# A change to a kernel

A Trainium2 kernel in raw Bass. Each change is traced through the code before it is run; then its result is given, and at the end why.

## The inputs

From the reference program:

~~~python
kernel_name = 'mk_early_fusion_embed_d1_tok_img768_r4_b86a06'
~~~

The reference program's inputs, by name, type and shape:

~~~text
x: float32 [8, 3, 112, 112]
x_txt: int32 [8, 512]
L0_tok_W_proj: float32 [192, 768]
L0_tok_b_proj: float32 [192]
L0_tok_gamma: float32 [192]
L0_tok_beta: float32 [192]
L0_txt_emb: float32 [8000, 192]
L0_txt_Wq: float32 [4, 192, 192]
L0_txt_bq: float32 [4, 192]
L0_txt_Wk: float32 [4, 192, 192]
L0_txt_bk: float32 [4, 192]
L0_txt_Wv: float32 [4, 192, 192]
L0_txt_bv: float32 [4, 192]
L0_txt_Wo: float32 [4, 192, 192]
L0_txt_bo: float32 [4, 192]
L0_txt_g1: float32 [4, 192]
L0_txt_bn1: float32 [4, 192]
L0_txt_W1: float32 [4, 192, 768]
L0_txt_bw1: float32 [4, 768]
L0_txt_W2: float32 [4, 768, 192]
L0_txt_bw2: float32 [4, 192]
L0_txt_g2: float32 [4, 192]
L0_txt_bn2: float32 [4, 192]
L0_attn_W_qkv: float32 [2304, 192]
L0_attn_scale: float32 [12]
L0_attn_W_out: float32 [192, 768]
L0_attn_b_out: float32 [192]
L0_ffn_gate_w: float32 [192, 8]
L0_ffn_w_up: float32 [8, 192, 768]
L0_ffn_b_up: float32 [8, 768]
L0_ffn_w_down: float32 [8, 768, 192]
L0_ffn_b_down: float32 [8, 192]
~~~

## The kernel

This version passes the check below. Parts that the changes do not touch are left out, as marked.

~~~python
import numpy as np
import concourse.bass as bass
from concourse import mybir
from contextlib import ExitStack
F32 = mybir.dt.float32
F32R = mybir.dt.float32r
BF16 = mybir.dt.bfloat16
I32 = mybir.dt.int32
U32 = mybir.dt.uint32
ALU = mybir.AluOpType
ACT = mybir.ActivationFunctionType
AX = mybir.AxisListType.X
B, IMG, TXT, D = 8, 49, 512, 192
N = IMG + TXT
P = 128
KC = 96
EPS = 1e-5
LAYERS, H1, DK = 4, 12, 16
FF = 768
H2, DH = 12, 64
EXPERTS = 8
VOCAB = 8000
BIG = 987654321.0
BASE = 16
def rsqrt_steps(nc, g, tick, rstd, mv, var_eps, half, pool, count):
    g.sem_inc(tick, 1)
# ... lines 27 to 126 stand in the diff
    for i, step in enumerate(main):
        out.append(step)
# ... lines 129 to 142 left out
    def value(self, turn, name, step, turns_back=0):
# ... lines 144 to 152 left out
        before = order[j - RING]
        name = "dve" if before[0] in self.on_dve else "act"
        return name, self.value(turn, name, before, turns_back=1 if j < RING else 0)
# ... lines 156 to 161 left out
        for i, step in enumerate(every):
# ... lines 163 to 165 left out
        free, used, opened, self.buffer, self.before = list(free), {}, {}, {}, {}
        self.free_at_start = None
        for i, step in enumerate(every):
# ... lines 169 to 189 left out
        before = [i for i in self.where.get(step, []) if i < now + self.skip]
# ... lines 191 to 203 left out
def half_steps(s, without=""):
# ... lines 205 to 214 left out
    for k in ORDER:
        step = next(left[k])
# ... lines 217 to 222 left out
        if step[0] == "ln" and step[2] == 2 and "r" not in without:
            out.append(("res", o))
    return out
def stream(s, wanted):
    return [x for x in half_steps(s, "".join(k for k in "epmjhfrw" if k not in wanted))]
def last_part(step):
# ... lines 229 to 235 stand in the diff
CLOSE = stream(0, "hf")
def added(name, step):
# ... lines 238 to 244 stand in the diff
    return int(kind in {"mm": JOBS + ("pv",), "act": ON_ACT, "dve": ON_DVE}[name] and last_part(step))
class Encoder:
# ... lines 247 to 250 left out
        return None if step[0] not in JOBS else step[:-1] if step[0] in PARTS else step
    closes = staticmethod(last_part)
def encoder_phase(nc, dram, tokens):
    TURNS = LAYERS * B // 2
    start = {n: BASE for n in Encoder.names}
    R_AHEAD = Region(Encoder, [], AHEAD, start, -1, range(RING))
    R_FIRST = Region(Encoder, AHEAD, FIRST, R_AHEAD.end(), 0, range(RING))
# ... lines 258 to 264 left out
    with ExitStack() as ctx:
        sb = lambda n, s, d=F32: ctx.enter_context(nc.sbuf_tensor(n, s, d))
        sem = lambda n: ctx.enter_context(nc.semaphore(n))
        two = lambda n, s, d=F32: [sb(f"{n}{i}", s, d) for i in range(2)]
        ident = sb("ident", [P, P])
        raw = {"wqk": sb("wqk", [P, 2, 2 * D]), "w1": sb("w1", [P, 2, FF])}
        wqk, w1 = ([sb(f"{n}_{part}", raw[n].shape, F32R) for part in ("hi", "lo")] for n in ("wqk", "w1"))
# ... lines 272 to 277 left out
        rows = sb("enc_rows", [P, 6, D])
        h_in = two("h_in", [P, 4, D])
        res = two("res", [P, 4, D])
# ... lines 281 to 287 left out
        vals = two("vals", [P, 4, H1, 32])
        mx = two("mx", [P, 4, H1])
        probs = two("probs", [P, 4, 2, TXT])
        o_raw = sb("o_raw", [P, 3, TXT])
        inv = sb("inv", [P, 4, H1])
# ... lines 293 to 295 left out
        h1 = sb("h1", [P, 4, D])
        h1T_hi = sb("h1T_hi", [P, 2, TXT], F32R)
        h1T_lo = sb("h1T_lo", [P, TXT], F32R)
        relu = sb("relu", [P, 6, TXT])
        y = o = sb("y", [P, 4, D])
        yn = sb("yn", [P, 4, D])
        h_out = sb("h_out", [P, 4, D])
        stats = sb("stats", [P, 4, 6])
        mv = sb("mv", [P, 4, 2])
        rstd = sb("rstd", [P, 4])
        var_eps = sb("var_eps", [P, 4])
        half = sb("half", [P, 4])
        ring = [ctx.enter_context(nc.psum_tensor(f"ring{i}", [P, 2, 512], F32)) for i in range(RING)]
        acc = [ctx.enter_context(nc.psum_tensor(f"acc{i}", [P, 512], F32)) for i in range(2)]
        qk_dram = [nc.dram_tensor(f"qk_scratch{s}", [2, 2 * D, TXT], F32, kind="Internal").ap() for s in range(2)]
        fixed_in, mm, act, dve, ln, pool = (sem(n) for n in ("fixed_in", "mm", "act", "dve", "ln", "pool"))
        wx_in, wo_in, b1_in, w2_in, bo_in, norm1_in, norm2_in = (
            sem(n) for n in ("wx_in", "wo_in", "b1_in", "w2_in", "bo_in", "norm1_in", "norm2_in"))
        raw_in = {"wqk": sem("wqk_in"), "w1": sem("w1_in")}
        h_loaded, res_in, spilled, max_in, stored = ([sem(f"{n}{s}") for s in range(2)] for n in
                                                     ("h_loaded", "res_in", "spilled", "max_in", "stored"))
        stacked = [[sem(f"stacked{s}_{g}") for g in range(3)] for s in range(2)]
        ones_set, tick = sem("ones_set"), sem("tick")
        h_dram = tokens[0:B * N, :].rearrange("(b n) d -> b n d", n=N)[:, IMG:N, :].rearrange(
            "b (i p) d -> b p i d", p=P)
        sems = {"mm": mm, "act": act, "dve": dve, "ln": ln, "pool": pool}
        def per_turn(R, it, each, more):
            return it * each + (R.turn0 * each + more)
        def await_step(engine, R, it, name, step, now):
            value = R.done(it, name, step, now)
# ... lines 326 to 331 stand in the diff
            pe.wait_ge(fixed_in, 16)
            pe.wait_ge(ones_set, 1)
            def product(out, w, cols, hi, lo):
                w_hi, w_lo = w
                for n, (a, c, x) in enumerate(((w_hi, 0, hi[:, 0, :]), (w_hi, 0, lo[:, :]), (w_lo, 0, hi[:, 0, :]),
                                               (w_hi, 1, hi[:, 1, :]), (w_lo, 1, hi[:, 1, :]))):
                    last = nc.tensor.matmul(out, a[:, c, cols], x, start=(n == 0), stop=(n == 4))
                return last
# ... lines 340 to 346 stand in the diff
                        freed = R.freed(it, now)
                        if freed:
                            pe.wait_ge(sems[freed[0]], freed[1])
                    if kind == "tx":
                        pe.wait_ge(h_loaded[s], 16 if R is R_AHEAD else per_turn(R, it, 16, 32))
# ... lines 352 to 458 left out
        def _(sc):
            def steps(R, it):
                for now, step in enumerate(R.steps):
# ... lines 462 to 464 left out
                    if kind == "ev":
                        g = step[2]
# ... lines 467 to 472 stand in the diff
                    sc.wait_ge(mm, R.done(it, "mm", step, now + 1))
                    if kind == "ot":
                        nc.scalar.activation(oT[:, :, :], buf[0:KC, :, :], ACT.Copy).then_inc(act, 1)
                    elif kind == "tx":
# ... lines 477 to 484 left out
                    elif kind == "maxt":
# ... lines 486 to 488 left out
                        for r in range(2):
                            p0 = 64 * r + 3 * DK
# ... lines 491 to 516 left out
        def _(v):
            def steps(R, it):
                at = [R.sums["ln"][R.skip]]
# ... lines 520 to 526 left out
                def moments():
                    for i in range(4):
                        last = nc.vector.bn_stats(stats[:, i, :], y[:, i, :])
                        if i < 3:
                            last.then_inc(ln, 1)
                            at[0] += 1
                    link(last)
                    v.sem_inc(tick, 1)
                    for i in range(4):
                        nc.vector.bn_aggr(mv[:, i, :], stats[:, i, :]).then_inc(ln, 1)
# ... lines 537 to 542 stand in the diff
                            nc.vector.tensor_scalar(yn[:, i, :], y[:, i, :], mv[:, i, 0:1], rstd[:, i:i + 1],
                                                    ALU.subtract, ALU.mult).then_inc(ln, 1)
                            at[0] += 1
# ... lines 546 to 548 left out
                    if kind == "qk":
                        m = step[2]
                        v.wait_ge(act, R.done(it, "act", step, now + 1))
                        nc.vector.scalar_tensor_tensor(qk_lo[:, m, :], buf[:, 0, :], bqk[:, m:m + 1],
                                                       qk_hi[:, m, :].bitcast(F32), ALU.add, ALU.subtract).then_inc(dve, 1)
                        continue
                    if kind == "ft":
                        v.wait_ge(act, R.done(it, "act", step, now + 1))
                        nc.vector.tensor_tensor(h1T_lo[:, :], buf[:, 0, :], h1T_hi[:, 0, :].bitcast(F32), ALU.subtract)
                        nc.vector.tensor_tensor(h1T_hi[D - P:P, 1, :], buf[0:D - P, 1, :], h1T_hi[0:D - P, 1, :].bitcast(F32),
                                                ALU.subtract).then_inc(dve, 1)
                        continue
# ... lines 561 to 566 stand in the diff
                                                heads[:, :, :, 0:DK],
                                                inv[:, 2 * a:2 * a + 2, :].rearrange("p a (h d) -> p a h d", d=1).to_broadcast([P, 2, H1, DK]),
                                                ALU.mult).then_inc(dve, 1)
# ... lines 570 to 579 left out
                    elif kind in ("wo", "f2"):
                        await_step(v, R, it, "pool", ("res", s) if kind == "wo" else ("ln", s, 1), now)
                        r = res[s]
                        v.wait_ge(ln, ln_value())
                        link_y = nc.vector.tensor_tensor(y[:, :, :].rearrange("p (a b) d -> p a (b d)", a=2), buf[:, :, 0:2 * D],
                                                         r[:, :, :].rearrange("p (a b) d -> p a (b d)", a=2), ALU.add)
                        link_y.then_inc(dve, 1)
# ... lines 587 to 604 stand in the diff
                steps(R_LOOP, it)
            for R in (R_FINAL, R_CLOSE):
                steps(R, 0)
        @block.gpsimd
        def _(g):
            def lane(name):
                return {"bo": 0, "g1": 1, "bn1": 2, "bw2": 3, "g2": 4, "bn2": 5}[name]
            wide = lambda name: rows[:, lane(name):lane(name) + 1, :].to_broadcast([P, 4, D])
            def steps(R, it):
                for now, step in enumerate(R.steps):
# ... lines 615 to 632 stand in the diff
                        g.sem_inc(tick, 1)
                        nc.gpsimd.tensor_copy(hT_hi[:, :, :], hT[:, :, :]).then_inc(pool, 1)
                        g.wait_ge(pool, at + 1)
                        nc.gpsimd.tensor_tensor(hT_lo[:, :], hT[:, 0, :], hT_hi[:, 0, :].bitcast(F32), ALU.subtract).then_inc(pool, 1)
                        g.wait_ge(pool, at + 2)
                        nc.gpsimd.tensor_tensor(hT_hi[D - P:P, 1, :], hT[0:D - P, 1, :], hT_hi[0:D - P, 1, :].bitcast(F32),
                                                ALU.subtract).then_inc(pool, 1)
# ... lines 640 to 649 left out
                    elif kind == "ln":
# ... lines 651 to 656 left out
                        at = R.done(it, "pool", step, now + 1) - (3 if which == 1 else 2)
                        nc.gpsimd.tensor_tensor(out[:, :, :], yn[:, :, :], wide("g1" if which == 1 else "g2"),
                                                ALU.mult).then_inc(pool, 1)
                        g.wait_ge(pool, at + 1)
                        nc.gpsimd.tensor_tensor(out[:, :, :], out[:, :, :], wide("bn1" if which == 1 else "bn2"),
                                                ALU.add).then_inc(pool, 1)
# ... lines 663 to 670 stand in the diff
                steps(R_LOOP, it)
            for R in (R_FINAL, R_CLOSE):
                steps(R, 0)
        @block.sync
        def _(sp):
# ... lines 676 to 681 left out
            def load_project_weights(layer):
                rows_192(wv, dram["wv"][layer], wx_in)
                sp.dma_start(bqk[:, :], dram["bqk"][layer]).then_inc(wx_in, 16)
                sp.dma_start(bv[:, :], dram["bv2"][layer].partition_broadcast(P)).then_inc(wx_in, 16)
            def load_raw(name, layer):
                rows_192(raw[name], dram[name][layer], raw_in[name])
# ... lines 688 to 708 left out
            def stack(R, it, s, g, now):
# ... lines 710 to 713 left out
                for r in range(2):
                    for st, first, parts in ((q_st, 0, (0, 1, 0)), (k_st, D, (0, 0, 1))):
                        for c, part in enumerate(parts):
                            src = qk_dram[s][part][first:first + D, :].rearrange("(t r d) n -> r d t n", r=2, d=DK)
                            p0 = 64 * r + DK * c
# ... lines 719 to 723 left out
            def steps(R, it):
# ... lines 725 to 728 left out
                for now, step in enumerate(R.steps, 1):
                    s = step[1]
                    if step in (("exp", 0, 0, 1), ("exp", 1, 0, 1)):
                        if R is not R_FIRST:
                            store(R, it, s, (turn + 3) % 4 * 2 + s, now)
                        if s == 0 and R is not R_FINAL:
                            await_step(sp, R, it, "dve", ("v", 1, 1), now)
                            sp.sem_inc(tick, 1)
                            load_project_weights((turn + 1) // 4)
                            await_step(sp, R, it, "pool", ("split", "wqk"), now)
                            sp.sem_inc(tick, 1)
                            load_raw("wqk", (turn + 2) // 4 % LAYERS)
                        if s == 1 and R is not R_FIRST:
# ... lines 742 to 752 stand in the diff
                            sp.wait_ge(stored[s], per_turn(R, it, 16, 0))
                            sp.sem_inc(tick, 1)
                        sp.dma_start(h_in[s][:, :, :], h_dram[(turn + 2) % 4 * 2 + s]).then_inc(h_loaded[s], 16)
                    if step == ("f2", s, 3) and R is not R_CLOSE and not (R is R_FINAL and s == 0):
                        await_step(sp, R, it, "dve", step, now)
                        sp.sem_inc(tick, 1)
                        sp.dma_start(res[s][:, :, :], h_dram[(turn + 1 - s) % 4 * 2 + s]).then_inc(res_in[s], 16)
# ... lines 760 to 770 left out
                    if step == ("f2", 1, 3) and R is not R_CLOSE:
# ... lines 772 to 774 left out
                        if R is not R_FINAL:
                            await_step(sp, R, it, "pool", ("split", "w1"), now)
                            sp.sem_inc(tick, 1)
                            load_raw("w1", (turn + 1) // 4)
                    if step == ("exp", 1, 0, 3) and R is not R_FINAL:
                        await_step(sp, R, it, "pool", ("res", 1), now)
                        sp.sem_inc(tick, 1)
                        load_rows((turn + 1) // 4, 0, 1, bo_in)
# ... lines 783 to 788 stand in the diff
                        if at == now:
# ... lines 790 to 809 stand in the diff
                steps(R_LOOP, it)
# ... lines 811 to 813 left out
            for s in range(2):
                sp.wait_ge(stored[s], 16 * TURNS + 16)
                sp.wait_ge(h_loaded[s], 16 * (TURNS + 1))
# ... lines 817 to 821 left out
TILES = [(i, min(P, N - P * i)) for i in range((N + P - 1) // P)]
# ... lines 823 to 848 left out
A_AHEAD = ([("ln", 0), ("ln", 1), ("t", 0), ("t", 1)] + [("qk", c, h) for h in (0, 2) for c in "qk"]
           + [x for h in range(GH) for i, _ in TILES for x in (("max", h, i), ("sum", h, i))] + [("lse", 0), ("maxt", 0)])
A_FIRST = batch_steps(["w"])
# ... lines 852 to 865 left out
        kind = step[0]
# ... lines 867 to 870 left out
        return int(kind in {"mm": Attention.on_pe + ("pv",), "act": ("t", "sum", "lse", "maxt", "exp"),
                            "dve": ("qk", "v", "max", "lse", "maxt", "take", "wo")}[name])
# ... lines 873 to 879 left out
    R_AHEAD = Region(Attention, [], A_AHEAD, start, -1, range(RING))
    R_FIRST = Region(Attention, A_AHEAD, A_FIRST, R_AHEAD.end(), 0, range(RING))
# ... lines 882 to 889 left out
        sb = lambda n, s, d=F32: ctx.enter_context(nc.sbuf_tensor(n, s, d))
        sem = lambda n: ctx.enter_context(nc.semaphore("a_" + n))
# ... lines 892 to 894 left out
        wqk = sb("a_wqk", [KC, 2, 2 * H2 * DH])
# ... lines 896 to 907 left out
        vals = sb("a_vals", [P, 5, H2, DH])
# ... lines 909 to 912 left out
        probs = [sb(f"a_probs{i}", [P, 2, N]) for i in range(5)]
        oT = sb("a_oT", [P, 6, N])
        stats = sb("a_stats", [P, 5, 6])
        mv = sb("a_mv", [P, 5, 2])
        rstd = sb("a_rstd", [P, 5])
        var_eps = sb("a_var_eps", [P, 5])
        half = sb("a_half", [P, 5])
        ring = [ctx.enter_context(nc.psum_tensor(f"a_ring{i}", [P, 2, 512], F32)) for i in range(RING)]
        acc = ctx.enter_context(nc.psum_tensor("a_acc", [P, 2, 512], F32))
        fixed_in, ready, loaded, loaded_again, mm, act, dve, ln, pool, stored = (sem(n) for n in (
            "fixed_in", "ready", "loaded", "loaded_again", "mm", "act", "dve", "ln", "pool", "stored"))
        placed = [sem(f"placed{p}") for p in range(PAIRS)]
        max_in = [sem(f"max_in{g}") for g in range(GROUPS)]
        rst, pool_res, tick = sem("rst"), sem("pool_res"), sem("tick")
        sems = {"mm": mm, "act": act, "dve": dve, "pool": pool}
        def per_batch(R, it, each, more):
            return it * each + (R.turn0 * each + more)
        def await_step(engine, R, it, name, step, now):
            value = R.done(it, name, step, now)
            if value is not None:
                engine.wait_ge(sems[name], value)
        def next_batch(R, h):
            return 1 if h < GH else 0
        block = ctx.enter_context(nc.Block())
# ... lines 937 to 1265 left out
GT = 12
BLOCK = 2 * P
NBLOCKS = (2 * B * N + EXPERTS * (BLOCK - 1)) // BLOCK
PLACES = 4
# ... lines 1270 to 1275 left out
        sb = lambda n, s, d=F32: ctx.enter_context(nc.sbuf_tensor(n, s, d))
        sem = lambda n: ctx.enter_context(nc.semaphore("r_" + n))
# ... lines 1278 to 1284 left out
        stats = sb("r_stats", [P, GT, 6])
        mv = sb("r_mv", [P, GT, 2])
        rstd = sb("r_rstd", [P, GT])
        var_eps = sb("r_var_eps", [P, GT])
        half = sb("r_half", [P, GT])
        ps_t = ctx.enter_context(nc.psum_tensor("r_ps_t", [P, 2, GT * P], F32))
        ps_g = ctx.enter_context(nc.psum_tensor("r_ps_g", [P, 512], F32))
        fixed_in, zeroed, padded, filled, loaded, ln, rst, mm_t, mm_g, xt_done, lg_done, kept, tick = (
            sem(n) for n in ("fixed_in", "zeroed", "padded", "filled", "loaded", "ln", "rst", "mm_t", "mm_g", "xt", "lg",
                             "kept", "tick"))
        rows = lambda t, k: t[:, :].rearrange("(g i p) d -> g p i d", p=P, i=GT)[k]
        block = ctx.enter_context(nc.Block())
        @block.sync
        def _(sp):
            sp.dma_start(ident[:, :], dram["ident"]).then_inc(fixed_in, 16)
            sp.dma_start(gate_w[:, :, :], dram["gate_w"]).then_inc(fixed_in, 16)
            sp.wait_ge(zeroed, 1)
            sp.dma_start(fused[B * N:P * T_ALL, :], zeros[0:P - R_LAST, 0, :]).then_inc(padded, 16)
            sp.wait_ge(padded, 16)
            with sp.Fori(0, turns) as it:
                sp.wait_ge(ln, it * (3 * GT) + BASE)
                sp.dma_start(h[:, :, :], rows(fused, it)).then_inc(loaded, 16)
                sp.wait_ge(ln, it * (3 * GT) + (BASE + 3 * GT))
                sp.dma_start(rows(normed, it), xn[:, :, :]).then_inc(kept, 16)
                sp.wait_ge(lg_done, it + (BASE + 1))
                sp.dma_start(rows(logits_dram, it), logits[:, :, :]).then_inc(kept, 16)
            sp.wait_ge(kept, 32 * turns + BASE)
            sp.wait_ge(filled, 16)
        @block.gpsimd
        def _(g):
            nc.gpsimd.memset(half[:, :], -0.5)
            with g.Fori(0, turns) as it:
                g.wait_ge(ln, it * (3 * GT) + (BASE + 2 * GT))
                rsqrt_steps(nc, g, tick, rstd[:, :], mv[:, :, 1], var_eps[:, :], half[:, :], rst, it * 2 + 1)
        @block.tensor
        def _(pe):
            pe.wait_ge(fixed_in, 32)
            with pe.Fori(0, turns) as it:
                pe.wait_ge(ln, it * (3 * GT) + (BASE + 3 * GT))
                pe.wait_ge(xt_done, it + BASE)
                for c in range(2):
                    for i in range(GT):
                        last = nc.tensor.transpose(ps_t[0:KC, c, P * i:P * i + P], xn[:, i, KC * c:KC * c + KC], ident[:, :])
                last.then_inc(mm_t, 1)
                pe.wait_ge(xt_done, it + (BASE + 1))
                pe.wait_ge(lg_done, it + BASE)
                for i in range(GT):
                    for c in range(2):
                        last = nc.tensor.matmul(ps_g[:, EXPERTS * i:EXPERTS * i + EXPERTS], xT[:, c, P * i:P * i + P],
                                                gate_w[:, c, :], start=(c == 0), stop=(c == 1))
                last.then_inc(mm_g, 1)
        @block.scalar
        def _(sc):
            sc.wait_ge(zeroed, 1)
            sc.dma_start(slots_in[:, :].rearrange("(p n) d -> p n d", p=P),
                         zeros[:, :, :].to_broadcast([P, NBLOCKS * BLOCK // P, D])).then_inc(filled, 16)
            with sc.Fori(0, turns) as it:
                sc.wait_ge(mm_t, it + 1)
                nc.scalar.activation(xT[:, :, :], ps_t[0:KC, :, :], ACT.Copy).then_inc(xt_done, 1)
        @block.vector
        def _(v):
            nc.vector.memset(zeros[:, :, :], 0.0).then_inc(zeroed, 1)
            for s in (ln, xt_done, lg_done, kept):
                v.sem_inc(s, BASE)
            with v.Fori(0, turns) as it:
                v.wait_ge(loaded, it * 16 + 16)
                for i in range(GT):
                    nc.vector.bn_stats(stats[:, i, :], h[:, i, :]).then_inc(ln, 1)
                v.wait_ge(ln, it * (3 * GT) + (BASE + GT))
                v.sem_inc(tick, 1)
                for i in range(GT):
                    nc.vector.bn_aggr(mv[:, i, :], stats[:, i, :]).then_inc(ln, 1)
                v.wait_ge(rst, it * 2 + 2)
                v.wait_ge(kept, it * 32 + BASE)
                for i in range(GT):
                    nc.vector.tensor_scalar(xn[:, i, :], h[:, i, :], mv[:, i, 0:1], rstd[:, i:i + 1],
                                            ALU.subtract, ALU.mult).then_inc(ln, 1)
                v.wait_ge(mm_g, it + 1)
                nc.vector.tensor_copy(logits[:, :, :].rearrange("p i e -> p (i e)"), ps_g[:, 0:GT * EXPERTS]).then_inc(lg_done, 1)
def place_phase(nc, dram, logits_dram, normed, slots_in, expert_rows, weight, slot):
    E, T = EXPERTS, T_ALL
    with ExitStack() as ctx:
        sb = lambda n, s, d=F32: ctx.enter_context(nc.sbuf_tensor(n, s, d))
        sem = lambda n: ctx.enter_context(nc.semaphore("p_" + n))
# ... lines 1369 to 1378 left out
        before = sb("p_before", [P, P])
# ... lines 1380 to 1399 left out
        ps = [ctx.enter_context(nc.psum_tensor(f"p_ps{k}", [P, 512], F32)) for k in range(2)]
        fixed_in, lg_in, xn_in, done, exp_done, mm, kept, scattered = (
            sem(n) for n in ("fixed_in", "lg_in", "xn_in", "done", "exp", "mm", "kept", "scattered"))
        block = ctx.enter_context(nc.Block())
# ... lines 1404 to 1481 left out
            link(nc.vector.tensor_copy(rows_i[:, :, :].rearrange("p n k -> p k n"), rows_f[:, :, :]), "rows")
        @block.sync
        def _(sp):
            sp.dma_start(logits[:, :, :], logits_dram[:, :].rearrange("(t p) e -> p t e", p=P)).then_inc(lg_in, 16)
            for dst, src in ((valid[:, :], dram["valid"]), (before[:, :], dram["before"]), (lane[:, :], dram["lane"]),
                             (levels[:, :], dram["levels"].partition_broadcast(P)),
                             (numbers[:, :], dram["numbers"].partition_broadcast(P)),
                             (upto[:, :, :], dram["upto"].partition_broadcast(P))):
                sp.dma_start(dst, src).then_inc(fixed_in, 16)
            sp.dma_start(xn[:, :, :], normed[:, :].rearrange("(t p) d -> p t d", p=P)).then_inc(xn_in, 16)
            sp.wait_ge(done, progress["rows"])
            sp.dma_start(expert_rows[:, :].rearrange("(n p) k -> p n k", p=P), rows_i[:, :, :]).then_inc(kept, 16)
            sp.wait_ge(kept, 16)
        @block.scalar
        def _(sc):
            sc.wait_ge(done, progress["shifted"])
            nc.scalar.activation(ex[:, :, :], logits[:, :, :], ACT.Exp).then_inc(exp_done, 1)
        @block.tensor
        def _(pe):
            pe.wait_ge(fixed_in, 96)
            pe.wait_ge(done, progress["selected"])
            rhs = sel[:, :, :].rearrange("p t e -> p (t e)")
            nc.tensor.matmul(ps[0][:, 0:T * E], before[:, :], rhs, start=True, stop=True)
            nc.tensor.matmul(ps[1][:, 0:T * E], ones[:, :], rhs, start=True, stop=True).then_inc(mm, 1)
        @block.gpsimd
        def _(g):
            g.wait_ge(xn_in, 16)
            g.wait_ge(done, progress["slots"])
            for i in range(T):
                r = P if i < T - 1 else R_LAST
                for k in range(2):
                    g.indirect_dma_start(slots_in, bass.IndirectOffsetOnAxis(ap=slot[0:r, k, i:i + 1], axis=0),
                                         xn[0:r, i, :], None).then_inc(scattered, 16)
            g.wait_ge(scattered, 32 * T)
BUFFERS = 6
# ... lines 1517 to 1527 left out
M_AHEAD = [("hi", 0, 0), ("hi", 0, 1), ("lo", 0, 0), ("hi", 0, 2), ("lo", 0, 1), ("t", 0)]
M_FIRST = blocks_turn(["last"])
# ... lines 1530 to 1536 left out
        return step if step[0] in ("t", "up", "down") else None
# ... lines 1538 to 1547 left out
    R_AHEAD = Region(Blocks, [], M_AHEAD, start, -1, range(BUFFERS))
    R_FIRST = Region(Blocks, M_AHEAD, M_FIRST, R_AHEAD.end(), 0, range(BUFFERS))
# ... lines 1550 to 1557 left out
        sb = lambda n, s, d=F32: ctx.enter_context(nc.sbuf_tensor(n, s, d))
        each = lambda n, s, d=F32: [sb(f"m_{n}{b}", s, d) for b in range(PLACES)]
        sem = lambda n: ctx.enter_context(nc.semaphore("m_" + n))
# ... lines 1561 to 1575 left out
        fixed_in, mm, act, dve, tick = (sem(n) for n in ("fixed_in", "mm", "act", "dve", "tick"))
        which_in, gathered, x_in, stored = ([sem(f"{n}{b}") for b in range(PLACES)] for n in ("which_in", "gathered", "x_in", "stored"))
        sems = {"mm": mm, "act": act, "dve": dve}
        block = ctx.enter_context(nc.Block())
        of_block = lambda t, n: t[:, :].rearrange("(n i p) d -> n p i d", p=P, i=2)[n]
        def per_turn(R, it, each, more):
            return it * each + (R.turn0 * each + more)
        def await_step(engine, R, it, name, step, now):
            value = R.done(it, name, step, now)
            if value is not None:
                engine.wait_ge(sems[name], value)
# ... lines 1587 to 1615 left out
        def _(g):
            rows_768 = dram["wup_rows"].rearrange("r (c f) -> (r c) f", c=2)
            with g.Fori(0, turns) as it:
                for b in range(PLACES):
                    g.wait_ge(which_in[b], it * 16 + 16)
                    g.sem_inc(tick, 1)
                    for dst, table, k, r in ((wup[b][:, 0, :], rows_768, 0, P), (wup[b][0:LOW, 1, :], rows_768, 1, LOW),
                                             (bup[b][:, :], dram["bup_rows"], 2, P),
                                             (wdown[b][:, :, :].rearrange("p k d -> p (k d)"), dram["wdown_rows"], 2, P),
                                             (bdown[b][:, :], dram["bdown"], 3, P)):
                        g.indirect_dma_start(dst, None, table,
                                             bass.IndirectOffsetOnAxis(ap=which[b][0:r, k:k + 1], axis=0)).then_inc(gathered[b], 16)
# ... lines 1628 to 1728 left out
def combine_phase(nc, fused, slots_out, weight, slot, out_dram):
    T, CH = T_ALL, 6
    chunks = T // CH
    with ExitStack() as ctx:
        sb = lambda n, s, d=F32: ctx.enter_context(nc.sbuf_tensor(n, s, d))
        sem = lambda n: ctx.enter_context(nc.semaphore("c_" + n))
        h = sb("c_h", [P, T, D])
        got = [sb(f"c_got{k}", [P, T, D]) for k in range(2)]
        h_in, set_up, done, stored = (sem(n) for n in ("h_in", "set_up", "done", "stored"))
        gathered = [sem(f"gathered{c}") for c in range(chunks)]
        rows = lambda t, c: t[0:P * (T - 1), :].rearrange("(t p) d -> p t d", p=P)[:, CH * c:min(CH * c + CH, T - 1), :]
        block = ctx.enter_context(nc.Block())
        @block.gpsimd
        def _(g):
            g.wait_ge(set_up, 1)
            for i in range(T):
                r = P if i < T - 1 else R_LAST
                for k in range(2):
                    g.indirect_dma_start(got[k][0:r, i, :], None, slots_out,
                                         bass.IndirectOffsetOnAxis(ap=slot[0:r, k, i:i + 1], axis=0)).then_inc(gathered[i // CH], 16)
        @block.vector
        def _(v):
# ... lines 1751 to 1754 left out
            at = 0
# ... lines 1756 to 1769 left out
        def _(sp):
            sp.dma_start(h[:, :, :], fused[:, :].rearrange("(t p) d -> p t d", p=P)).then_inc(h_in, 16)
            for c in range(chunks):
                sp.wait_ge(done, 3 * c + 3)
                last = min(CH * c + CH, T - 1)
                sp.dma_start(rows(out_dram, c), h[:, CH * c:last, :]).then_inc(stored, 16)
            sp.dma_start(out_dram[P * (T - 1):B * N, :], h[0:R_LAST, T - 1, :]).then_inc(stored, 16)
            sp.wait_ge(stored, 16 * (chunks + 1))
def experts_phase(nc, dram, fused, out_dram):
# ... lines 1779 to 1784 left out
    with ExitStack() as ctx:
        weight = ctx.enter_context(nc.sbuf_tensor("weight", [P, 2, T_ALL], F32))
        slot = ctx.enter_context(nc.sbuf_tensor("slot", [P, 2, T_ALL], U32))
# ... lines 1788 to 1790 left out
        combine_phase(nc, fused, slots_out, weight, slot, out_dram)
# ... lines 1792 to 1798 stand in the diff
def kernel(**inputs):
# ... lines 1800 to 1848 left out
    arrays, dram = {}, {}
    for name, value in laid.items():
        arrays[f"in_{name}"] = con(value)
        dram[name] = nc.dram_tensor(f"in_{name}", value.shape, mybir.dt.from_np(value.dtype), kind="ExternalInput").ap()
# ... lines 1853 to 1856 left out
~~~

## The check

Each version is built for the chip and then run in the instruction-level simulator with its race detector on. The run must end, and the outputs must be finite and agree with the reference within bounds. A version can fail by a data race, a semaphore race, a deadlock, NaN or inf, wrong values, a read of memory that it has not written, or a refusal by the build. The simulator fills memory that was never written with NaN and refuses most reads of bytes that still belong to an earlier tile.

## Change 1, to the kernel above

~~~diff
--- before.py
+++ after.py
@@ -27,100 +27,6 @@
     nc.gpsimd.tensor_scalar(var_eps, mv, EPS, None, ALU.add).then_inc(pool, 1)
     g.wait_ge(pool, count)
     nc.gpsimd.tensor_tensor(rstd, var_eps, half, ALU.pow).then_inc(pool, 1)
-def embed_phase(nc, dram, tokens):
-    TILES = B * TXT // P
-    IT = B * IMG // 98
-    KT = 768 // P
-    with ExitStack() as ctx:
-        sb = lambda n, s, d=F32: ctx.enter_context(nc.sbuf_tensor(n, s, d))
-        sem = lambda n: ctx.enter_context(nc.semaphore(n))
-        ids = sb("ids", [P, TILES], I32)
-        idf = sb("idf", [P, TILES])
-        neg = sb("neg", [P, TILES])
-        idu = sb("idu", [P, TILES], U32)
-        words = sb("words", [P, TILES, D])
-        pos = sb("pos", [P, 4, D])
-        patches = sb("patches", [P, KT, B * IMG])
-        wproj = sb("wproj", [P, KT, D])
-        rows = sb("tok_rows", [P, 3, D])
-        y = sb("tok_y", [P, IT, D])
-        z = sb("tok_z", [P, IT, D])
-        zero = sb("zero_rows", [P, D])
-        stats = sb("tok_stats", [P, IT, 6])
-        mv = sb("tok_mv", [P, IT, 2])
-        rstd = sb("tok_rstd", [P, IT])
-        var_eps = sb("tok_var_eps", [P, IT])
-        half = sb("tok_half", [P, IT])
-        ps = [ctx.enter_context(nc.psum_tensor(f"tok_ps{i}", [P, 512], F32)) for i in range(IT)]
-        ids_in, loaded, gathered, mm, dve, pool, stored = (
-            sem(n) for n in ("ids_in", "tok_loaded", "gathered", "tok_mm", "tok_dve", "tok_pool", "tok_stored"))
-        tick = sem("tok_tick")
-        block = ctx.enter_context(nc.Block())
-        @block.sync
-        def _(sp):
-            sp.dma_start(ids[:, :], dram["ids"]).then_inc(ids_in, 16)
-            sp.dma_start(patches[:, :, :], dram["patches"]).then_inc(loaded, 16)
-            sp.dma_start(wproj[:, :, :], dram["wproj"]).then_inc(loaded, 16)
-            sp.dma_start(rows[:, :, :], dram["tok_rows"].partition_broadcast(P)).then_inc(loaded, 16)
-            sp.dma_start(pos[:, :, :], dram["pos"]).then_inc(loaded, 16)
-            sp.wait_ge(pool, 7)
-            for b in range(B):
-                sp.dma_start(tokens[b * N + IMG:(b + 1) * N, :].rearrange("(i p) d -> p i d", p=P),
-                             words[:, 4 * b:4 * b + 4, :]).then_inc(stored, 16)
-            sp.wait_ge(dve, 6 + 4 * IT)
-            for b in range(B):
-                p0 = IMG * (b % 2)
-                sp.dma_start(tokens[b * N:b * N + IMG, :], z[p0:p0 + IMG, b // 2, :]).then_inc(stored, 16)
-            sp.wait_ge(stored, 16 * 2 * B)
-        @block.gpsimd
-        def _(g):
-            g.wait_ge(dve, 4)
-            for i in range(TILES):
-                g.indirect_dma_start(words[:, i, :], None, dram["emb"],
-                                     bass.IndirectOffsetOnAxis(ap=idu[:, i:i + 1], axis=0)).then_inc(gathered, 16)
-            g.wait_ge(dve, 4 + 3 * IT)
-            nc.gpsimd.memset(half[:, :], -0.5).then_inc(pool, 1)
-            g.wait_ge(pool, 1)
-            rsqrt_steps(nc, g, tick, rstd[0:98, :], mv[0:98, :, 1], var_eps[0:98, :], half[0:98, :], pool, 2)
-            g.wait_ge(gathered, 16 * TILES)
-            g.wait_ge(loaded, 64)
-            for i in range(4):
-                v = words[:, :, :].rearrange("p (b i) d -> p i b d", i=4)[:, i, :, :]
-                nc.gpsimd.tensor_tensor(v, v, pos[:, i:i + 1, :].to_broadcast([P, B, D]), ALU.add).then_inc(pool, 1)
-        @block.tensor
-        def _(pe):
-            pe.wait_ge(loaded, 64)
-            for i in range(IT):
-                for k in range(KT):
-                    last = nc.tensor.matmul(ps[i][0:98, 0:D], patches[:, k, 98 * i:98 * i + 98], wproj[:, k, :],
-                                            start=(k == 0), stop=(k == KT - 1))
-                last.then_inc(mm, 1)
-        @block.vector
-        def _(v):
-            v.wait_ge(ids_in, 16)
-            nc.vector.tensor_copy(idf[:, :], ids[:, :]).then_inc(dve, 1)
-            v.wait_ge(dve, 1)
-            nc.vector.tensor_scalar(neg[:, :], idf[:, :], 0.0, float(VOCAB), ALU.is_lt, ALU.mult).then_inc(dve, 1)
-            v.wait_ge(dve, 2)
-            nc.vector.tensor_tensor(idf[:, :], idf[:, :], neg[:, :], ALU.add).then_inc(dve, 1)
-            v.wait_ge(dve, 3)
-            nc.vector.tensor_scalar(idu[:, :], idf[:, :], 0.0, float(VOCAB - 1), ALU.max, ALU.min).then_inc(dve, 1)
-            for i in range(IT):
-                v.wait_ge(mm, i + 1)
-                nc.vector.tensor_tensor(y[0:98, i, :], ps[i][0:98, 0:D], rows[0:98, 0, :], ALU.add).then_inc(dve, 1)
-                v.wait_ge(dve, 5 + 3 * i)
-                nc.vector.bn_stats(stats[0:98, i, :], y[0:98, i, :]).then_inc(dve, 1)
-                v.wait_ge(dve, 6 + 3 * i)
-                nc.vector.bn_aggr(mv[0:98, i, :], stats[0:98, i, :]).then_inc(dve, 1)
-            v.wait_ge(pool, 3)
-            for i in range(IT):
-                nc.vector.tensor_scalar(z[0:98, i, :], y[0:98, i, :], mv[0:98, i, 0:1], rstd[0:98, i:i + 1],
-                                        ALU.subtract, ALU.mult).then_inc(dve, 1)
-            c = 4 + 4 * IT
-            v.wait_ge(dve, c)
-            nc.vector.tensor_tensor(y[0:98, :, :], z[0:98, :, :], rows[0:98, 1:2, :].to_broadcast([98, IT, D]), ALU.mult).then_inc(dve, 1)
-            v.wait_ge(dve, c + 1)
-            nc.vector.tensor_tensor(z[0:98, :, :], y[0:98, :, :], rows[0:98, 2:3, :].to_broadcast([98, IT, D]), ALU.add).then_inc(dve, 1)
 RING = 3
 def spread(main, side):
     out, done = [], 0
@@ -229,7 +135,9 @@
     return step[0] not in PARTS or step[-1] == PARTS[step[0]] - 1
 def first_part(step):
     return step[0] not in PARTS or step[-1] == 0
-AHEAD = [("split", "both")] + stream(0, "j") + stream(1, "jw") + [("res", 0)] + stream(1, "m")
+AHEAD = ([("split", "wqk", 0)] + stream(0, "j")[:1] + [("image", 0)] + stream(0, "j")[1:] + stream(1, "jw")[:1] + [("image", 1)]
+         + stream(1, "jw")[1:4] + [("image", 2)] + stream(1, "jw")[4:] + [("split", "w1", 0), ("res", 0)]
+         + [("words", b) for b in range(2, B)] + stream(1, "m"))
 FIRST = half_steps(0, "hf") + half_steps(1)
 BODY = half_steps(0) + half_steps(1)
 FINAL = half_steps(0, "j") + half_steps(1, "mjr")
@@ -238,7 +146,7 @@
     kind = step[0]
     if name == "pool":
         if kind == "split":
-            return 4 if step[1] == "both" else 2
+            return 2
         return {"tx": 3, "wo": 2, "f2": 2, "res": 1, "ln": 3 if kind == "ln" and step[2] == 1 else 2}.get(kind, 0) * last_part(step)
     if name == "ln":
         return {"nt": 1, "wo": 8, "f2": 8, "ln": 4}.get(kind, 0) * last_part(step)
@@ -326,6 +234,22 @@
             if value is not None:
                 engine.wait_ge(sems[name], value)
         CHUNKS = ((P, slice(0, P)), (D - P, slice(P, D)))
+        IT, IR = B * IMG // 98, 98
+        ids_in, pos_in, patches_in, tok_mm, tok_dve, tok_pool, tok_sum, tok_stored, image_stored = (
+            sem(n) for n in ("ids_in", "pos_in", "patches_in", "tok_mm", "tok_dve", "tok_pool", "tok_sum", "tok_stored", "image_stored"))
+        gathered, word_stored = [sem(f"gathered{b}") for b in range(B)], [sem(f"word_stored{s}") for s in range(2)]
+        one = lambda t: t.rearrange("p a b -> p (a b)")
+        ids = o_raw[:, 2, 0:B * 4].bitcast(I32)
+        idf, neg = (o_raw[:, k, 0:B * 4] for k in range(2))
+        idu = one(inv[:, :, :])[:, 0:B * 4].bitcast(U32)
+        pos, tok_y = y, h1
+        tok_z = one(o_raw[:, :, :])[:, 0:IT * D].rearrange("p (i d) -> p i d", d=D)
+        in_probs = [t[:, :, :, :].rearrange("p a b n -> p (a b n)") for t in probs]
+        patches = in_probs[0][:, 0:6 * B * IMG].rearrange("p (k n) -> p k n", k=6)
+        wproj = in_probs[1][:, 0:6 * D].rearrange("p (k d) -> p k d", k=6)
+        tok_rows = in_probs[1][:, 6 * D:9 * D].rearrange("p (k d) -> p k d", k=3)
+        words = ([t[:, :, :] for t in h_in] + [one(relu[:, :, :])[:, 4 * D * k:4 * D * k + 4 * D].rearrange("p (i d) -> p i d", d=D)
+                                               for k in range(4)] + [yn[:, :, :], h_out[:, :, :]])
         block = ctx.enter_context(nc.Block())
         @block.tensor
         def _(pe):
@@ -340,7 +264,14 @@
             def steps(R, it):
                 for now, step in enumerate(R.steps):
                     kind, s = step[0], step[1]
-                    if kind in ("ev", "ln", "res", "split"):
+                    if step == ("image", 0):
+                        pe.wait_ge(patches_in, 48)
+                        for i in range(IT):
+                            for k in range(6):
+                                last = nc.tensor.matmul(acc[i // 2][0:IR, D * (i % 2):D * (i % 2) + D], patches[:, k, IR * i:IR * i + IR],
+                                                        wproj[:, k, :], start=(k == 0), stop=(k == 5))
+                            last.then_inc(tok_mm, 1)
+                    if kind in ("ev", "ln", "res", "split", "image", "words"):
                         continue
                     if kind != "pv":
                         buf = ring[R.buffer[now]]
@@ -467,6 +398,8 @@
                         await_step(sc, R, it, "mm", ("pv", s, 2 * g + 1), now)
                         if g == 0:
                             await_step(sc, R, it, "mm", ("nt", 1 - s, 1), now)
+                        if R is R_FIRST and s == 0 and g == 0:
+                            sc.wait_ge(image_stored, 16 * B)
                         nc.scalar.activation(o_raw[:, g, :], acc[(3 * s + g) % 2][:, :], ACT.Copy).then_inc(act, 1)
                         continue
                     buf = ring[R.buffer[now]]
@@ -537,6 +470,26 @@
                         at[0] += 1
                 for now, step in enumerate(R.steps):
                     kind, s = step[0], step[1]
+                    if step == ("image", 0):
+                        v.wait_ge(patches_in, 48)
+                        for i in range(IT):
+                            v.wait_ge(tok_mm, i + 1)
+                            nc.vector.tensor_tensor(tok_y[0:IR, i, :], acc[i // 2][0:IR, D * (i % 2):D * (i % 2) + D],
+                                                    tok_rows[0:IR, 0, :], ALU.add).then_inc(tok_dve, 1)
+                            v.wait_ge(tok_dve, 5 + 3 * i)
+                            nc.vector.bn_stats(stats[0:IR, i, :], tok_y[0:IR, i, :]).then_inc(tok_dve, 1)
+                            v.wait_ge(tok_dve, 6 + 3 * i)
+                            nc.vector.bn_aggr(mv[0:IR, i, :], stats[0:IR, i, :]).then_inc(tok_dve, 1)
+                    elif step == ("image", 2):
+                        v.wait_ge(tok_pool, 2)
+                        c = 4 + 4 * IT
+                        for i in range(IT):
+                            nc.vector.tensor_scalar(tok_z[0:IR, i, :], tok_y[0:IR, i, :], mv[0:IR, i, 0:1], rstd[0:IR, i:i + 1],
+                                                    ALU.subtract, ALU.mult).then_inc(tok_dve, 1)
+                        for k, op in ((1, ALU.mult), (2, ALU.add)):
+                            v.wait_ge(tok_dve, c + k - 1)
+                            nc.vector.tensor_tensor(tok_z[0:IR, :, :], tok_z[0:IR, :, :],
+                                                    tok_rows[0:IR, k:k + 1, :].to_broadcast([IR, IT, D]), op).then_inc(tok_dve, 1)
                     if kind == "ln":
                         await_step(v, R, it, "pool", ("wo", s, 1) if step[2] == 1 else ("f2", s, 3), now)
                         for i in range(4):
@@ -561,6 +514,8 @@
                     v.wait_ge(mm, R.done(it, "mm", step, now + 1))
                     if kind == "nt":
                         a = step[2]
+                        if R is R_FIRST and a == 0:
+                            v.wait_ge(tok_stored, 16 * (B - 4))
                         heads = buf[:, :, 0:H1 * 32].rearrange("p a (h d) -> p a h d", d=32)
                         link(nc.vector.reciprocal(inv[:, 2 * a:2 * a + 2, :], heads[:, :, :, DK]))
                         nc.vector.tensor_tensor(o[:, 2 * a:2 * a + 2, :].rearrange("p a (h d) -> p a h d", d=DK),
@@ -587,18 +542,38 @@
                         v.wait_ge(dve, R.done(it, "dve", step, now + 1))
                         moments()
                 assert at[0] == R.sums["ln"][-1]
+            def add_places(b):
+                v.wait_ge(gathered[b], 64)
+                v.wait_ge(pos_in, 16)
+                nc.vector.tensor_tensor(res[b][:, :, :], words[b], pos[:, :, :], ALU.add)
+                nc.vector.tensor_tensor(h_in[b][:, :, :], words[b], pos[:, :, :], ALU.add).then_inc(tok_sum, 1)
+                v.wait_ge(tok_sum, b + 1)
+                v.sem_inc(res_in[b], 16)
+                v.sem_inc(h_loaded[b], 16)
+            v.wait_ge(ids_in, 16)
+            nc.vector.tensor_copy(idf, ids).then_inc(tok_dve, 1)
+            v.wait_ge(tok_dve, 1)
+            nc.vector.tensor_scalar(neg, idf, 0.0, float(VOCAB), ALU.is_lt, ALU.mult).then_inc(tok_dve, 1)
+            v.wait_ge(tok_dve, 2)
+            nc.vector.tensor_tensor(idf, idf, neg, ALU.add).then_inc(tok_dve, 1)
+            v.wait_ge(tok_dve, 3)
+            nc.vector.tensor_scalar(idu, idf, 0.0, float(VOCAB - 1), ALU.max, ALU.min).then_inc(tok_dve, 1)
             for buf in ring:
-                nc.vector.memset(buf[:, :, :], 0.0)
+                last = nc.vector.memset(buf[:, :, :], 0.0)
+            last.then_inc(ones_set, 1)
             for s in range(2):
                 nc.vector.memset(k_st[s][:, :, :].bitcast(F32), 1.0)
+                if s == 0:
+                    add_places(0)
                 nc.vector.memset(q_st[s][:, :, :].bitcast(F32), 0.0)
-                last = nc.vector.memset(vals[s][:, :, :, :], 1.0)
-            last.then_inc(ones_set, 1)
+                nc.vector.memset(vals[s][:, :, :, :], 1.0).then_inc(ones_set, 1)
+                if s == 0:
+                    add_places(1)
             v.sem_inc(mm, BASE)
             v.sem_inc(dve, BASE)
             v.sem_inc(ln, BASE)
             v.wait_ge(wx_in, 80)
-            v.wait_ge(ones_set, 1)
+            v.wait_ge(ones_set, 3)
             for R in (R_AHEAD, R_FIRST, R_SECOND):
                 steps(R, 0)
             with v.Fori(0, LOOPS) as it:
@@ -615,18 +590,27 @@
                     kind, s = step[0], step[1]
                     if kind == "split":
                         at = R.done(it, "pool", step, now + 1) - added("pool", step)
-                        for name in ("wqk", "w1") if s == "both" else (s,):
-                            if s == "both":
-                                g.wait_ge(raw_in[name], 64)
-                            else:
-                                g.wait_ge(raw_in[name], per_turn(R, it, 64, 192 if name == "wqk" else 64))
-                                await_step(g, R, it, "mm", ("qk", 1, 2) if name == "wqk" else ("f1", 1, 2, 1), now)
-                            hi, lo = wqk if name == "wqk" else w1
-                            g.sem_inc(tick, 1)
-                            nc.gpsimd.tensor_copy(hi[:, :, :], raw[name][:, :, :]).then_inc(pool, 1)
-                            g.wait_ge(pool, at + 1)
-                            nc.gpsimd.tensor_tensor(lo[:, :, :], raw[name][:, :, :], hi[:, :, :].bitcast(F32), ALU.subtract).then_inc(pool, 1)
-                            at = at + 2
+                        if R is R_AHEAD:
+                            g.wait_ge(raw_in[s], 64)
+                        else:
+                            g.wait_ge(raw_in[s], per_turn(R, it, 64, 192 if s == "wqk" else 64))
+                            await_step(g, R, it, "mm", ("qk", 1, 2) if s == "wqk" else ("f1", 1, 2, 1), now)
+                        hi, lo = wqk if s == "wqk" else w1
+                        g.sem_inc(tick, 1)
+                        nc.gpsimd.tensor_copy(hi[:, :, :], raw[s][:, :, :]).then_inc(pool, 1)
+                        g.wait_ge(pool, at + 1)
+                        nc.gpsimd.tensor_tensor(lo[:, :, :], raw[s][:, :, :], hi[:, :, :].bitcast(F32), ALU.subtract).then_inc(pool, 1)
+                    elif step == ("image", 1):
+                        g.wait_ge(tok_dve, 4 + 3 * IT)
+                        rsqrt_steps(nc, g, tick, rstd[0:IR, :], mv[0:IR, :, 1], var_eps[0:IR, :], half[0:IR, :], tok_pool, 1)
+                    elif kind == "words":
+                        if s == 2:
+                            gather(2)
+                        if s + 1 < B:
+                            gather(s + 1)
+                        g.wait_ge(gathered[s], 64)
+                        g.wait_ge(pos_in, 16)
+                        nc.gpsimd.tensor_tensor(words[s], words[s], pos[:, :, :], ALU.add).then_inc(tok_pool, 1)
                     elif kind == "tx":
                         at = R.done(it, "pool", step, now + 1) - 3
                         await_step(g, R, it, "act", step, now + 1)
@@ -663,8 +647,15 @@
                         if which == 1:
                             g.wait_ge(pool, at + 2)
                             nc.gpsimd.tensor_tensor(res[s][:, :, :], out[:, :, :], wide("bw2"), ALU.add).then_inc(pool, 1)
+            def gather(b):
+                for i in range(4):
+                    g.indirect_dma_start(words[b][:, i, :], None, dram["emb"],
+                                         bass.IndirectOffsetOnAxis(ap=idu[:, 4 * b + i:4 * b + i + 1], axis=0)).then_inc(gathered[b], 16)
             nc.gpsimd.memset(half[:, :], -0.5)
             g.sem_inc(pool, BASE)
+            g.wait_ge(tok_dve, 4)
+            for b in range(2):
+                gather(b)
             for R in (R_AHEAD, R_FIRST, R_SECOND):
                 steps(R, 0)
             with g.Fori(0, LOOPS) as it:
@@ -742,11 +733,21 @@
                             await_step(sp, R, it, "pool", ("ln", 1, 2), now)
                             sp.sem_inc(tick, 1)
                             load_rows(turn // 4, 4, 6, norm2_in)
-                    if step == ("split", "both"):
+                    if step[0] == "split" and R is R_AHEAD:
                         await_step(sp, R, it, "pool", step, now)
-                        for name in ("wqk", "w1"):
-                            load_raw(name, 0)
-                    if step == ("tx", s):
+                        load_raw(s, 0)
+                    if step == ("image", 2):
+                        sp.wait_ge(tok_dve, 6 + 4 * IT)
+                        for b in range(B):
+                            p0 = IMG * (b % 2)
+                            sp.dma_start(tokens[b * N:b * N + IMG, :], tok_z[p0:p0 + IMG, b // 2, :]).then_inc(image_stored, 16)
+                    if step[0] == "words":
+                        sp.wait_ge(tok_pool, 2 + s - 1)
+                        sp.dma_start(h_dram[s], words[s]).then_inc(word_stored[s % 2] if s < 4 else tok_stored, 16)
+                        if s < 4:
+                            sp.wait_ge(word_stored[s % 2], 16)
+                            sp.dma_start(h_in[s % 2][:, :, :], h_dram[s]).then_inc(h_loaded[s % 2], 16)
+                    if step == ("tx", s) and R is not R_AHEAD:
                         await_step(sp, R, it, "mm", step, now)
                         sp.sem_inc(tick, 1)
                         if R is R_LOOP:
@@ -783,6 +784,7 @@
                     if step == ("qk", s, 2):
                         spill(R, it, s, now)
                         if R is R_AHEAD:
+                            sp.wait_ge(ones_set, 2 + s)
                             for g in range(3):
                                 stack(R, it, s, g, now)
                     for (s, g), at in stack_at.items():
@@ -790,20 +792,21 @@
                             stack(R, it, s, g, now)
             for s in range(2):
                 sp.sem_inc(stored[s], 16)
+            sp.dma_start(ids, dram["ids"]).then_inc(ids_in, 16)
+            sp.dma_start(pos[:, :, :], dram["pos"]).then_inc(pos_in, 16)
             sp.dma_start(ident[:, :], dram["ident"]).then_inc(fixed_in, 16)
             load_raw("wqk", 0)
+            sp.dma_start(patches, dram["patches"]).then_inc(patches_in, 16)
+            sp.dma_start(wproj, dram["wproj"]).then_inc(patches_in, 16)
+            sp.dma_start(tok_rows, dram["tok_rows"].partition_broadcast(P)).then_inc(patches_in, 16)
+            load_project_weights(0)
             load_raw("w1", 0)
-            load_project_weights(0)
-            for s in range(2):
-                sp.dma_start(h_in[s][:, :, :], h_dram[s]).then_inc(h_loaded[s], 16)
-                sp.dma_start(res[s][:, :, :], h_dram[s]).then_inc(res_in[s], 16)
             load_rows(0, 0, 1, bo_in)
             load_wo(0)
             load_b1(0)
             load_w2(0)
             load_rows(0, 1, 4, norm1_in)
             load_rows(0, 4, 6, norm2_in)
-            sp.wait_ge(ones_set, 1)
             for R in (R_AHEAD, R_FIRST, R_SECOND):
                 steps(R, 0)
             with sp.Fori(0, LOOPS) as it:
@@ -1792,7 +1795,6 @@
 def build(nc, dram, out):
     tokens = nc.dram_tensor("tokens", [(B + 1) * N, D], F32, kind="Internal").ap()
     fused = nc.dram_tensor("fused", [P * T_ALL, D], F32, kind="Internal").ap()
-    embed_phase(nc, dram, tokens)
     encoder_phase(nc, dram, tokens)
     attention_phase(nc, dram, tokens, fused)
     experts_phase(nc, dram, fused, out.rearrange("b n d -> (b n) d"))
~~~

### Trace

1. The hunks in order.
   - `embed_phase` goes, with its block and its eight PSUM tensors' worth of separate use (`ps[i]`, one bank per image tile).
   - `AHEAD` gains `image` 0..2, `words` 2..7 and two split steps; `added` returns 2 per split.
   - The encoder gets nine semaphore names, the lists `gathered` and `word_stored`, and aliases: `ids`, `idf`, `neg`, `tok_z` in `o_raw`; `idu` in `inv`; `pos` = `y`; `tok_y` = `h1`; patches and weights in `probs`; `words` in `h_in`, `relu`, `yn`, `h_out`.
   - PE: image matmuls into `acc[0]` and `acc[1]`.
   - ScalarE: `image_stored` wait before the first `o_raw` write.
   - VectorE: image normalisation, `tok_stored` wait, `add_places`, id arithmetic, `ones_set` now reaching 3.
   - GpSimd: splits one by one, `gather`, word sums.
   - SP: stores of image and words, new loads, `tx` reload not in `R_AHEAD`, `ones_set` wait moved to the stacks.
   - `build` drops the call.

2. Id aliases. Does `tok_z` overwrite ids still in use? `tok_z` takes 4·192 = 768 floats: row 0 of `o_raw` and 256 of row 1, over `idf` and `neg`. Both are finished at `tok_dve` 4, and `tok_z` is written at `image` 2 on the same VectorE queue, after `tok_dve` counts of 5 and above were waited on. `idu` lies in `inv`, whose first writer is `nt` with `a == 0` in `R_FIRST`, behind `v.wait_ge(tok_stored, 16 * (B - 4))` = 64. Four stores of words 4..7 give 64, each issued after its `tok_pool` count, so gather 7 is done. Closed.

3. `pos` = `y`. The same wait of 64 puts the last `words` sum before `nt` writes `o` = `y`. Closed for VectorE.

4. Word slots. `relu` has 6·512 = 3072 floats, four slots of 768 for b = 2..5; `yn` is 6, `h_out` is 7. `words` 2 and 3 are stored with `word_stored[s % 2]`, waited at 16 each, before SP issues stores 4..7. The later writers of `relu` follow the first `nt`, so they sit behind 64.

5. First tokens. `add_places(0)` waits `gathered[0]` at 64 (four gathers) and `pos_in` 16, writes `res[0]` then `h_in[0]`, and raises `res_in`, `h_loaded` by 16 after `tok_sum`. PE's first `tx` needs 16. The reload of `h_in[0]` from `h_dram[2]` waits `tok_pool` 3; GpSimd reaches that after its own `tx` steps, which await ScalarE's `tx`, which awaits the transposes. So the overwrite follows the reads, and `h_loaded` reaches 32 as `per_turn(R, it, 16, 32)` asks in turn 0.

6. `ones_set`. PE's wait of 1 now covers only the ring memsets. The stacks wait `2 + s`: s = 0 needs `vals[0]`'s increment, after the `k_st[0]` and `q_st[0]` memsets on VectorE's FIFO queue. VectorE itself waits 3 before its steps. No early read shows.

7. Counts of `tok_dve`: ids 4; per image tile 3, so 4 + 12 = 16, which `image` 1 on GpSimd awaits; four scalings make 20 = `c`; two row operations make 21 and 22. SP waits `6 + 4 * IT` = 22. `tok_pool` is 2 after `rsqrt_steps` and 2 + s − 1 after word s: 3 for s = 2, 8 for s = 7. All agree. No engine waits for a count behind itself in these steps: SP's wait of 22 needs VectorE and GpSimd steps that need nothing that SP issues after that wait.

8. Image matmuls. The lines are `acc[i // 2][0:IR, D * (i % 2):D * (i % 2) + D]`, `start=(k == 0)`, then `last.then_inc(tok_mm, 1)`. Each `acc` is [P, 512] fp32, one 2 KiB bank. Tile 0 uses columns 0..191 of `acc[0]`, tile 1 columns 192..383 of the same bank; tiles 2 and 3 do the same in `acc[1]`. Does the second `start` damage the first sum? Tile 0's group has ended by then, and the flag clears bits, not data. Values stand.

9. Who reads that bank, and when? VectorE runs `v.wait_ge(tok_mm, i + 1)` and then `tensor_tensor(tok_y[0:IR, i, :], acc[i // 2]...)`. For i = 0 the wait is 1, met when tile 0's sixth matmul ends. PE has no wait between tile 0 and tile 1: the loop issues the six matmuls of tile 1 at once. So VectorE reads `acc[0]`, partitions 0..97, columns 0..191, while PE writes `acc[0]`, partitions 0..97, columns 192..383. The Trainium skill's PSUM page states that two engines on one bank and quadrant at the same time raise a collision even at disjoint columns, and that nothing arbitrates. The columns being disjoint does not close it.

10. Does timing keep them apart? Six fp32 matmuls of 192 columns follow immediately after the increment, and the read waits only for that same increment. So overlap is possible. At i = 2 VectorE reads `acc[1]` on `tok_mm` 3 while tile 3 is written into `acc[1]`: the same pair again. The removed code had `ps[i]`, one bank per tile, so its early reads never met PE in a bank; packing two tiles while keeping the per-tile increment lost that separation.

11. DRAM: words 4..7 are stored on SP with only `tok_stored`, which SP itself is not shown to wait on before `R_FIRST`'s `tx` reload of `h_dram[4]` and `h_dram[5]`. Whether left-out lines order them is not shown, so this stays undecided. The skill's DMA page says the same queue does not order a store before a later load.

12. Other image neighbours. `probs` holds patches until `image` 0 and `tok_rows` until `image` 2; the first `exp` needs `max` results that VectorE makes after `image` 2. `o_raw` is guarded by `image_stored` 128. These hold.

13. Weighing. Aliases, counts and waits of the new phase mostly close. The `acc` bank shared by PE's writes of an odd tile and VectorE's read of the even one has no line that orders it and arises on any ordinary schedule. The step 11 load would fall in the same class. The forecast is a race report, most likely as a PSUM bank conflict at `acc[0]`; the residual doubt is whether disjoint columns are reported.

Verdict before the run: it fails with a data race (chance of passing: 29 in 100).

### Result

The version failed with a data race.

~~~text
PsumBankConflict: PSUM bank conflict (core 0): DVE READ(acc0) and the earlier PE WRITE(acc0) both use PSUM bank 6, partitions 0-31, and nothing orders them: the earlier instruction is PE instruction #20 and engine DVE is only synchronized with PE instructions through #14.
Prior Instruction I-75 :  PE Matmult out=[dt.float32@acc0_set+192:[[512, 98], [1, 192]]] in=[dt.float32@probs1_set+960:[[4096, 128], [1, 192]], dt.float32@probs0_set+2058:[[4096, 128], [1, 98]]] start_tensor_calc=False stop_tensor_calc=True tile_size=(128, 128) tile_position=(0, 0)  update:S[tok_mm]++1
Current Instruction I-4211 : DVE TensorTensor wait:S[tok_mm]>=1 out=[dt.float32@h1_set:[[768, 98], [1, 192]]] in=[dt.float32@acc0_set:[[512, 98], [1, 192]], dt.float32@probs1_set+1152:[[4096, 98], [1, 192]]] op=AluOpType.add  update:S[tok_dve]++1
~~~

## Trying a fix

Steps 9 and 10 found this fault: DVE's read of `acc0`, released by `tok_mm` 1 and PE #14, meets PE #20, the sixth matmul of tile 1 at offset 192, in bank 6. The repair must make the first read of each pair await both tiles.

~~~diff
--- before.py
+++ after.py
@@ -474,5 +474,5 @@
                         v.wait_ge(patches_in, 48)
                         for i in range(IT):
-                            v.wait_ge(tok_mm, i + 1)
+                            v.wait_ge(tok_mm, i // 2 * 2 + 2)
                             nc.vector.tensor_tensor(tok_y[0:IR, i, :], acc[i // 2][0:IR, D * (i % 2):D * (i % 2) + D],
                                                     tok_rows[0:IR, 0, :], ALU.add).then_inc(tok_dve, 1)
~~~

The waits become 2, 2, 4, 4, so both groups of a bank have ended before VectorE reads it; tiles 2 and 3 go to `acc[1]` while `acc[0]` is read. PE raises `tok_mm` to 4 without waiting for these reads, so no deadlock arises and `tok_dve` counts stay the same. The remaining risk is a hidden race, such as the reload of `h_dram[4]` from step 11 or a later writer of an alias, whose order rests on left-out lines. Chance of passing: 82 in 100.

The patched version failed with a data race.

~~~text
RaceCondition: Single-core race (core 0)
READ(wqk) without proper synchronization with prior op WRITE(wqk) that updates wqk_in to 80, but this READ only waited on wqk_in >= 64. The prior op is SDMA packets on HWDGE queue of SP (qSPDynamicHW) engines 0,1,2,3,4,5,6,7,8,9,10,11,12,13,14,15 (#28 on engine 0).
Prior Instruction I-5870 :  SP DMACopy wait:S[pool]>=18 out=[dt.float32@wqk_set:[[768, 96], [1, 384]]] in=[dt.float32@in_wqk_set:[[768, 96], [1, 384]]] queue=qSPDynamicHW mode=Copy oob_is_err=True cce_op=AluOpType.bypass single_packet=False ant_dge_precooked=True  update:S[wqk_in]+=16
Current Instruction I-5352 :  PL TensorCopy out=[dt.float32r@wqk_hi_set:[[768, 128], [1, 768]]] in=[dt.float32@wqk_set:[[768, 128], [1, 768]]]  update:S[pool]++1
~~~

### A second try, on top of the first

The bank conflict no longer shows; another fault, which it hid, now does. SP's reload after `pool` 18 raises `wqk_in` from 64 to 80, while a `wqk_hi` copy waits for 64 only. `AHEAD` likely holds a second, two-element `("split", "wqk")` from `stream(1, "jw")`. The removed branch gave it `per_turn`, -64 + 192 = 128, and the wait for `("qk", 1, 2)`. The new test `R is R_AHEAD` gives it 64 and no such wait, and on SP it issues an extra reload, which would spoil the 192 awaited in turn 0. Only the added three-element steps may take the short path, on both engines. Step 11 left the load of `h_dram[4]` and `h_dram[5]` undecided; SP awaits `tok_stored` 64 there.

~~~diff
--- before.py
+++ after.py
@@ -591,5 +591,5 @@
                     if kind == "split":
                         at = R.done(it, "pool", step, now + 1) - added("pool", step)
-                        if R is R_AHEAD:
+                        if len(step) == 3:
                             g.wait_ge(raw_in[s], 64)
                         else:
@@ -734,5 +734,5 @@
                             sp.sem_inc(tick, 1)
                             load_rows(turn // 4, 4, 6, norm2_in)
-                    if step[0] == "split" and R is R_AHEAD:
+                    if step[0] == "split" and len(step) == 3:
                         await_step(sp, R, it, "pool", step, now)
                         load_raw(s, 0)
@@ -749,4 +749,6 @@
                             sp.dma_start(h_in[s % 2][:, :, :], h_dram[s]).then_inc(h_loaded[s % 2], 16)
                     if step == ("tx", s) and R is not R_AHEAD:
+                        if R is R_FIRST:
+                            sp.wait_ge(tok_stored, 16 * (B - 4))
                         await_step(sp, R, it, "mm", step, now)
                         sp.sem_inc(tick, 1)
~~~

`wqk_in` is awaited at 64, then 128, then 192, with one load of 64 before each, as in the passing version. The second split again follows the matmuls that read the old `wqk` halves. SP has issued all four stores of words 4 to 7 before `R_FIRST`, so its wait for 64 cannot block. What remains is the order of left-out steps in `AHEAD` and later writers of the aliased buffers, which neither run has reached. Chance of passing: 77 in 100.

The patched version passed the check.

The run confirms all three edits together; none of them was tested alone, and the patched version was not run on a chip. The patch cures both reported faults. That `AHEAD` holds a two-element split is a guess at left-out lines. Given up is the overlap of a tile's read with the matmuls of its bank's second tile. The reloads of `h_dram[4]` and `h_dram[5]` in `R_FIRST` now each wait for all four stores of words 4 to 7, not only for the store of the words that they read; whether left-out lines already ordered them so is not shown.

## Why change 1 failed

The rule comes from the first message and the PSUM page: two engines must be ordered by bank and quadrant, not by address. The removed `ps[i]` gave every tile a bank of its own. On a chip the first fault can do harm where the two overlap: the page measured a TensorE write against a VectorE read raising `PSUM_COLLISION`, with mostly wrong data read, even at disjoint columns.

The second fault has a rule of its own. A load into the bytes being read that the wait on the DMA semaphore does not count must be ordered after the read, or be known complete before it. Here neither holds, so the read can meet the later load in flight. Before the change the test `s == "both"` picked out only the first split. `R is R_AHEAD` picks out every split of that region.

The trace in hindsight. The forecast was right. Steps 9 and 10 decided it, and the message settles the doubt in step 13 about disjoint columns.

Step 1 is false in "its eight PSUM tensors' worth": `IT = B * IMG // 98` is 8·49 // 98 = 4, so there were four.

The trace counted `tok_dve` and `tok_pool` but not `raw_in`, so it missed that the test `R is R_AHEAD` is wider than the old `s == "both"`. The second run showed that fault.

Step 11's doubt, the `tx` reload of `h_dram[4]` and `h_dram[5]` before stores 4..7 are known complete, is not settled by the runs. The patched version removes it by a wait for `tok_stored` in `R_FIRST`, but no run shows that the wait was needed.

Steps 4, 5 and 12 rested partly on left-out step order.

To carry over. When a change packs several matmul outputs into one PSUM bank that earlier had a bank each, check that every read of the bank by another engine is ordered, before or after, against every matmul into the same quadrants of it, and not only against the matmuls of the columns that it reads. When a change replaces the test that picks out one step by a test on its region, check which other steps of that region now take the branch.
